# A change to a kernel

A Trainium2 kernel in Tile. Each change is traced through the code before it is run; then its result is given, and at the end why.

## The inputs

The reference program's inputs, by name, type and shape:

~~~text
L0_attn_x: float32 [2, 1024, 512]
L0_attn_Wq: float32 [512, 512]
L0_attn_bq: float32 [512]
L0_attn_Wkv: float32 [512, 128]
L0_attn_bkv: float32 [128]
L0_ffn_w1: float32 [1408, 512]
L0_ffn_w2: float32 [1408, 512]
L0_ffn_w3: float32 [512, 1408]
L1_attn_q_w: float32 [512, 512]
L1_attn_kv_w: float32 [256, 512]
L1_attn_c_w: float32 [512, 512]
L1_ffn_w_gate: float32 [512, 2048]
L1_ffn_w_up: float32 [512, 2048]
L1_ffn_w_down: float32 [2048, 512]
~~~

## The kernel

This version passes the check below. Parts that the changes do not touch are left out, as marked.

~~~python
import math
from contextlib import ExitStack
import concourse.bass as bass
import concourse.tile as tile
from concourse import mybir
from concourse.masks import make_causal_mask, make_identity
from concourse._compat import with_exitstack
F32 = mybir.dt.float32
BF16 = mybir.dt.bfloat16
F32R = mybir.dt.float32r
I32 = mybir.dt.int32
AF = mybir.ActivationFunctionType
ALU = mybir.AluOpType
AX = mybir.AxisListType
PSUM = bass.MemoryType.PSUM
P = 128
GT = 4
EPS_LN = 1e-5
@with_exitstack
def two_layer_sandwich(
    ctx: ExitStack,
    tc: tile.TileContext,
# ... lines 23 to 41 left out
):
    nc = tc.nc
    B, T, D = x.shape
    NT = B * T // P
    NG = NT // GT
    TB = T // P
    DC = D // P
    GW = GT * P
    H0 = f0_w1.shape[1]
    HC = H0 // P
    NS = f1_wd.shape[0]
    FF = NS * 4 * P
    xf = x.flatten_outer_dims().rearrange("(t p) d -> p t d", p=P)
    of = out.flatten_outer_dims().rearrange("(t p) d -> p t d", p=P)
    keep = ctx.enter_context(tc.tile_pool(name="keep", bufs=1))
    ps = ctx.enter_context(tc.tile_pool(name="ps", bufs=4, space=PSUM))
    n_o, n_ring = [0], [0]
    def ps_a(name):
        return ps.tile([P, 512], F32, tag="a", name=name)
    def ps_v(name):
        return ps.tile([P, 512], F32, tag="v", name=name, bufs=1)
    def ps_o(name):
        n_o[0] += 1
        if n_o[0] % 4 == 0:
            return ps_v(name)
        return ps.tile([P, 512], F32, tag="o", name=name, bufs=3)
    def ring(name, dtype=F32, shape=(P, 512)):
        n_ring[0] += 1
        if (n_ring[0] - 1) % 7 % 2:
            return ps.tile(list(shape), dtype, tag="o", name=name, bufs=3)
        return ps.tile(list(shape), dtype, tag="a", name=name)
    def ring8(name):
        n_ring[0] += 1
        k = (n_ring[0] - 1) % 8
        if k == 7:
            return ps_v(name)
        if k % 2:
            return ps.tile([P, 512], F32, tag="o", name=name, bufs=3)
        return ps_a(name)
    bank = [ps_a]
    ident = keep.tile([P, P], F32, tag="ident", name="ident")
    make_identity(nc, ident)
    ones = keep.tile([P, P], F32, tag="ones", name="ones")
    nc.gpsimd.memset(ones, 1.0)
    eps_t = keep.tile([P, 1], F32, tag="eps", name="eps_t")
    nc.gpsimd.memset(eps_t, EPS_LN)
    warm = keep.tile([P, 1], F32, tag="warm", name="warm")
    nc.scalar.activation(warm, eps_t, AF.Sqrt)
    x_sb = keep.tile([P, NT, D], F32, tag="x", name="x_sb")
    aw_stack, l0_stack, p0_stack = ExitStack(), ExitStack(), ExitStack()
    p0 = p0_stack.enter_context(tc.tile_pool(name="p0", bufs=1, side="right"))
    w0 = l0_stack.enter_context(tc.tile_pool(name="w0", bufs=1))
    s0 = l0_stack.enter_context(tc.tile_pool(name="s0", bufs=2))
    wq0 = p0.tile([P, DC, D], F32, tag="wq0", name="wq0")
    nc.scalar.dma_start(out=wq0, in_=a0_wq.rearrange("(c p) f -> p c f", p=P))
    wkv0 = p0.tile([P, DC, P], F32, tag="wkv0", name="wkv0")
    nc.scalar.dma_start(out=wkv0, in_=a0_wkv.rearrange("(c p) f -> p c f", p=P))
    w1 = w0.tile([P, DC, H0], F32R, tag="w1", name="w1")
    w2 = w0.tile([P, DC, H0], F32R, tag="w2", name="w2")
    w3 = w0.tile([P, HC, D], F32R, tag="w3", name="w3")
    def big(name, dtype):
        return s0.tile([P, DC * H0], dtype, tag="raw", name=name)
    def load_x(t0, t1):
        for t in range(t0, t1):
            nc.sync.dma_start(out=x_sb[:, t, :], in_=xf[:, t, :])
    def load_w(src, name):
        raw = big(f"raw_{name}", F32)
        s = src.rearrange("(c p) f -> p c f", p=P)
        n, f = s.shape[1:]
        for c in range(0, n, max(1, n // DC)):
            e = min(n, c + max(1, n // DC))
            nc.sync.dma_start(
                out=raw[:, c * f : e * f].rearrange("p (c f) -> p c f", f=f), in_=s[:, c:e, :]
            )
        return raw
    load_x(0, GT)
    bias = p0.tile([64, D + P], F32R, tag="bias", name="bias")
    ones_r = p0.tile([64, P], F32R, tag="ones_r", name="ones_r")
    braw = s0.tile([P, 2 * GW], F32, tag="hl", name="braw", bufs=4)[:64, : D + P]
    bhi = s0.tile([P, 2 * GW], F32R, tag="hl", name="bhi", bufs=4)[:64, : D + P]
# ... lines 122 to 133 left out
    def ln_stats(pool, srcs, name, roots=True):
        n = len(srcs)
        st = pool.tile([P, n, 6], F32, tag=f"st{n}", name=f"st_{name}")
        mv = pool.tile([P, n, 2], F32, tag=f"mv{n}", name=f"mv_{name}", bufs=4)
        rs = pool.tile([P, n], F32, tag=f"rs{n}", name=f"rs_{name}", bufs=4)
# ... lines 139 to 146 left out
    def inverse_root(pool, mv, n, name, rs=None):
        if rs is None:
            rs = pool.tile([P, n], F32, tag=f"rs{n}", name=f"rs_{name}", bufs=4)
        v = pool.tile([P, 2, n], F32, tag=f"nv{n}", name=f"nv_{name}", bufs=1)
        y = pool.tile([P, n], I32, tag=f"ny{n}", name=f"ny_{name}", bufs=1)
# ... lines 152 to 155 left out
        for _ in range(3):
# ... lines 157 to 160 left out
    def ln_apply(dst, src, mv, rs, k):
        nc.vector.tensor_scalar(
            dst, src, mv[:, k, 0:1], rs[:, k : k + 1], ALU.subtract, ALU.mult
        )
    def minus_mean(pool, mv, rs, n):
        nb = pool.tile([P, n], F32, tag=f"nb{n}", name=f"nb{n}", bufs=4)
        nc.vector.scalar_tensor_tensor(nb, mv[:, :, 0], -1.0, rs, ALU.mult, ALU.mult)
        return nb
    def transpose4(src, pt):
        for c in range(4):
            nc.tensor.transpose(pt[:, c * P : (c + 1) * P], src[:, c * P : (c + 1) * P], ident)
    def ln_residual(pool, src, t, name):
        mv, rs = ln_stats(pool, [src], name)
        tmp = pool.tile([P, D], F32, tag="tmp", name=f"tmp_{name}")
        ln_apply(tmp, src, mv, rs, 0)
        nc.gpsimd.tensor_tensor(x_sb[:, t, :], x_sb[:, t, :], tmp, ALU.add)
    NGRP, HPG, HD = 4, 8, 16
    NA = NGRP * HPG
    full = [P, NGRP, HPG, HD]
    ln0, scs, kvs = {}, {}, {}
    def l0_stats(g, ks=range(GT)):
        srcs = [x_sb[:, GT * g + k, :] for k in ks]
        mv, rs = ln_stats(s0, srcs, f"a0_{g}_{ks[0]}")
        for n, k in enumerate(ks):
            ln0[GT * g + k] = (mv, rs, n)
    xTs = {}
    def l0_pre(t):
        xn = s0.tile([P, D], F32, tag="xn", name=f"xna_{t}")
        ln_apply(xn, x_sb[:, t, :], *ln0.pop(t))
        pt = ps_o(f"pt_a0_{t}")
        transpose4(xn, pt)
        xTs[t] = p0.tile([P, DC, P], F32, tag="xT", name=f"xT_{t}", bufs=2)
        nc.scalar.copy(xTs[t].rearrange("p c t -> p (c t)"), pt)
    def l0_post(t):
# ... lines 195 to 200 left out
        kv = p0.tile([P, NGRP, 2, HD], F32, tag="kv", name=f"kv_{t}", bufs=NT - GT)
        nc.scalar.copy(kv.rearrange("p g s d -> p (g s d)"), pkv[:, :P])
        qk = p0.tile([P, NGRP, HPG, HD], F32, tag="qk", name=f"qk_{t}", bufs=2)
# ... lines 204 to 208 left out
        if k == 0:
            scs[g] = p0.tile([P, GT * NA, 1], F32, tag="sc", name=f"sc_{g}", bufs=NG)
# ... lines 211 to 215 left out
    def l0_softmax(g):
        sc = scs.pop(g)
        mx = p0.tile([P, GT * NA], F32, tag="mx", name=f"mx_{g}", bufs=1)
        nc.vector.tensor_reduce(mx, sc, AX.X, ALU.max)
        at = p0.tile([P, GT * NA, 1], F32, tag="at", name=f"at_{g}", bufs=1)
        nc.vector.tensor_tensor(at, sc, mx.unsqueeze(2), ALU.subtract)
        nc.scalar.activation(at, at, AF.Exp, scale=1.0 / math.sqrt(HD))
        sm = p0.tile([P, GT * NA], F32, tag="mx", name=f"sm_{g}", bufs=1)
        nc.vector.tensor_reduce(sm, at, AX.X, ALU.add)
        nc.vector.reciprocal(sm, sm)
        nc.vector.tensor_tensor(at, at, sm.unsqueeze(2), ALU.mult)
        return at
    def l0_values(g, at):
        x = Half()
        x.ao = []
        for k in range(GT):
            ao = p0.tile([P, D], F32, tag="ao", name=f"ao_{g}_{k}", bufs=GT)
# ... lines 233 to 242 left out
    def l0_add(g, x):
        for k in range(GT):
            ln_apply(x.ao[k], x.ao[k], x.mv, x.rs, k)
            xt = x_sb[:, GT * g + k, :]
            nc.gpsimd.tensor_tensor(xt, xt, x.ao[k], ALU.add)
    class Half:
        pass
    NQC = H0
    def junk_tile(name):
        return s0.tile([P, 2, GW], F32, tag="hl", name=name, bufs=4).rearrange("p s t -> p (s t)").bitcast(BF16)
    def quant_sums(raw, name):
        part = s0.tile([P, DC], F32, tag="part", name=f"part_{name}")
        for c in range(DC):
            nc.scalar.activation(
                junk_tile(f"abs_{name}_{c}")[:, :NQC], raw[:, c * NQC : (c + 1) * NQC], AF.Abs,
                accum_out=part[:, c : c + 1],
            )
        return part
    def quant_limits(part, name, pt):
        nc.tensor.matmul(pt[:, :DC], ones, part, start=True, stop=True)
        tot = s0.tile([P, 1], F32, tag="tot", name=f"tot_{name}")
        nc.vector.tensor_reduce(tot, pt[:, :DC], AX.X, ALU.add)
        th = s0.tile([P, 2], F32, tag="th", name=f"th_{name}", bufs=3)
        half = 0.5 / (P * DC * NQC)
        nc.vector.tensor_scalar(th[:, 0:1], tot, half, 0.5e-8, ALU.mult, ALU.add)
        nc.vector.tensor_scalar(th[:, 1:2], th[:, 0:1], -1.0, None, ALU.mult)
        return th
    def quant_apply(wt, raw, th, c):
        w = raw[:, c * NQC : (c + 1) * NQC]
        neg = junk_tile(f"neg_{c}")[:, :NQC]
        nc.vector.tensor_scalar(neg, w, th[:, 1:2], None, ALU.is_lt)
        nc.vector.scalar_tensor_tensor(
            wt.rearrange("p c f -> p (c f)")[:, c * NQC : (c + 1) * NQC],
            w, th[:, 0:1], neg, ALU.is_gt, ALU.subtract,
        )
    def l0_xT_stats(g):
        x = Half()
        x.g = g
        x.mv, x.rs = ln_stats(s0, [x_sb[:, GT * g + k, :] for k in range(GT)], f"f0_{g}")
        x.T = big(f"xTg_{g}", F32R)[:, : 2 * DC * GW].rearrange("p (s c t) -> p s c t", s=2, c=DC)
        x.n = {}
        return x
    def l0_xT_norm(x, k):
        x.n[k] = s0.tile([P, D], F32, tag="xn", name=f"xnf_{x.g}_{k}")
        ln_apply(x.n[k], x_sb[:, GT * x.g + k, :], x.mv, x.rs, k)
    def l0_xT(x, ks, pts):
        for k, pt in zip(ks, pts):
            transpose4(x.n.pop(k), pt)
        for k, pt in zip(ks, pts):
            src = pt.rearrange("p (c t) -> p c t", c=DC)
            cols = slice(k * P, (k + 1) * P)
            nc.scalar.copy(x.T[:, 0, :, cols], src)
            nc.vector.tensor_tensor(
                x.T[:, 1, :, cols], src, x.T[:, 0, :, cols].bitcast(F32), ALU.subtract
            )
    def l0_hidden(g, hc, xT):
# ... lines 299 to 307 left out
        h = s0.tile([P, GW], F32, tag="h", name=f"h0_{g}_{hc}")
        nc.scalar.activation(h, p1, AF.Sigmoid)
        nc.vector.tensor_tensor(h, h, p2, ALU.mult)
        hl = s0.tile([P, 2, GW], F32R, tag="hl", name=f"hl0_{g}_{hc}", bufs=4)
# ... lines 312 to 315 left out
    def l0_out(g, hc, hl):
# ... lines 317 to 324 left out
        if hc == HC - 1:
            po = pos0.pop(g)
            last = g == NG - 1
            pool = aw if last else s0
            mv, rs = ln_stats(pool, po, f"f0o_{g}")
            if last:
                nb = minus_mean(aw, mv, rs, GT)
            for k in range(GT):
                tmp = pool.tile([P, D], F32, tag="xn", name=f"tmp_{g}_{k}", bufs=2)
                if last and k % 2:
                    nc.scalar.activation(
                        tmp, po[k], AF.Identity, scale=rs[:, k : k + 1], bias=nb[:, k : k + 1]
                    )
                else:
                    ln_apply(tmp, po[k], mv, rs, k)
                xt = x_sb[:, GT * g + k, :]
                nc.gpsimd.tensor_tensor(xt, xt, tmp, ALU.add)
    NU = FF // (2 * P)
    HW = GW // 2
    dw = ctx.enter_context(tc.tile_pool(name="dw", bufs=2 * NU, space=bass.MemoryType.DRAM))
    kept, kept_down, pieces = {}, {}, []
    def left_piece(pool, tag, bufs, n, i):
        w = pool.tile([P, 8, 2, P], F32, tag=tag, name=f"wl_{n}_{i}", bufs=bufs)
        nc.sync.dma_start(
            out=w[:, 0:4].rearrange("p b c m -> p (b c m)"), in_=(f1_wg, f1_wu)[i][n]
        )
        kept[n, i] = dw.tile([P, 4, 2, P], F32, tag="kept", name=f"kept_{n}_{i}")
        a11, a12, a22, a21, s1_, s2_, s4_ = (w[:, k] for k in range(7))
        return kept[n, i], w, (
            (s1_, a21, a22, ALU.add), (s2_, s1_, a11, ALU.subtract),
            (a21, a11, a21, ALU.subtract), (s4_, a12, s2_, ALU.subtract),
        )
    def right_piece(pool, tag, bufs, S, j):
        w = pool.tile([P, 8, HW], F32, tag=tag, name=f"wr_{S}_{j}", bufs=bufs)
        nc.sync.dma_start(
            out=w[:, 0:4], in_=f1_wd[S].rearrange("p (b j d) -> p b j d", b=4, j=2)[:, :, j, :]
        )
        if j == 0:
            kept_down[S] = dw.tile([P, 4, 2, HW], F32, tag="keptd", name=f"keptd_{S}", bufs=NS)
        b11, b21, b22, b12, t1, t2, t4 = (w[:, k] for k in range(7))
        return kept_down[S][:, :, j, :], w, (
            (t1, b12, b11, ALU.subtract), (t2, b22, t1, ALU.subtract),
            (b12, b22, b12, ALU.subtract), (t4, b21, t2, ALU.subtract),
        )
# ... lines 369 to 371 left out
    def begin_piece(pool, tag, bufs):
        f, a, b = pieces.pop(0)
        begun.append(f(pool, tag, bufs, a, b))
    def end_piece(k=None):
        if begun:
            to, w, ops = begun[0]
            for op in ops if k is None else ops[k : k + 1]:
                nc.gpsimd.tensor_tensor(*op)
            if k is None or k == 3:
                nc.gpsimd.dma_start(out=to, in_=w[:, 3:7])
                begun.pop(0)
    NH, NKV, DK = 16, 4, 32
    REP = NH // NKV
    QK = D + NKV * DK
    NQ = T // GW
    dq = ctx.enter_context(
        tc.tile_pool(name="dq", bufs=B * NQ, space=bass.MemoryType.DRAM)
    )
    def transposed(src, pt, n=4):
        for c in range(n):
            nc.tensor.transpose(pt[:, c * P : (c + 1) * P], src[:, c * P : (c + 1) * P], ident)
# ... lines 393 to 396 left out
    def a1_start(b):
        st = Batch()
        st.b = b
        st.d, st.k, st.v = {}, {}, {}
        st.ln = {}
        st.oT = {}
        return st
    done = {}
    batches = {}
    def batch(b):
        if b not in batches:
            batches[b] = a1_start(b)
        return batches[b]
    def a1_stats(st, G):
        tiles = [x_sb[:, st.b * TB + G * GT + k, :] for k in range(GT)]
        mv, rs = ln_stats(aw, tiles, f"a1_{st.b}_{G}", roots=False)
        st.ln[G] = mv, rs, minus_mean(aw, mv, rs, GT)
    waiting_adds = []
    hold_adds = [False]
    def soon(f):
        if hold_adds[0]:
            waiting_adds.append(f)
        else:
            f()
    def flush():
        while waiting_adds:
            waiting_adds.pop(0)()
    def project_parts(st, i, on_act=False):
        nm = f"{st.b}_{i}"
        h = Task()
        G, ig = divmod(i, GT)
        cols = slice(ig * P, (ig + 1) * P)
        def first():
            if ig == 0:
                st.d[G] = dq.tile([2, P, NKV + 1, GW], F32, tag="dq", name=f"dq_{nm}")
                pool = aw if st.b == 0 else s1
                st.v[G] = pool.tile([P, GT, NKV * DK], F32, tag="v", name=f"v_{nm}", bufs=NQ)
                if G not in st.ln:
                    a1_stats(st, G)
            mv, rs, nb = st.ln[G]
            xn = aw.tile([P, D], F32, tag="xn", name=f"xn1_{nm}", bufs=2)
            if on_act:
                nc.scalar.activation(
                    xn, x_sb[:, st.b * TB + i, :], AF.Identity, scale=rs[:, ig : ig + 1],
                    bias=nb[:, ig : ig + 1],
                )
            else:
                ln_apply(xn, x_sb[:, st.b * TB + i, :], mv, rs, ig)
            pt = bank[0](f"pxt_{nm}")
            transposed(xn, pt)
            h.xT = aw.tile([P, DC, P], F32, tag="xT", name=f"xT1_{nm}", bufs=2)
            nc.scalar.copy(h.xT.rearrange("p c t -> p (c t)"), pt)
        def second():
# ... lines 450 to 455 left out
            for c in range(DC):
# ... lines 457 to 459 left out
                )
            nc.scalar.copy(st.v[G][:, ig, :], pkv[:, NKV * DK : 2 * NKV * DK])
            h.ra = aw.tile([P, NH + NKV, DK], F32, tag="ra", name=f"ra_{nm}", bufs=2)
            rbs = [
                aw.tile([P, NKV, DK], F32, tag="rbk", name=f"rbk_{nm}"),
                aw.tile([P, D], F32, tag="xn", name=f"rbq_{nm}", bufs=2)
                .rearrange("p (h f) -> p h f", f=DK),
            ]
            for h0, n, ps_qk, ct, sit, rb_h in (
                (NH, NKV, pkv, cos_t, sin_t, rbs[0]), (0, NH, pq, cosq_t, sinq_t, rbs[1])
            ):
                src = ps_qk[:, : n * DK].rearrange("p (h f) -> p h f", f=DK)
# ... lines 472 to 482 left out
        def third():
# ... lines 484 to 488 left out
            hi, lo = [
                aw.tile([P, NKV + 1, P], F32R, tag=f"hl{n}", name=f"hl{n}_{nm}") for n in range(2)
            ]
            for pt, c0, c1 in ((pk, NKV, NKV + 1), (pq, 0, NKV)):
                src = pt[:, : (c1 - c0) * P].rearrange("p (c t) -> p c t", t=P)
                nc.scalar.copy(hi[:, c0:c1, :], src)
# ... lines 495 to 500 left out
    with tc.manual_schedule(engines={mybir.EngineType.PE, mybir.EngineType.Pool}):
# ... lines 502 to 528 left out
        at = l0_softmax(0)
# ... lines 530 to 538 left out
        l0_post(9)
        l0_pre(11)
        quant_apply(w2, raw2, th2, 0)
        l0_post(10)
        xs = l0_xT_stats(0)
        l0_pre(12)
        quant_apply(w2, raw2, th2, 1)
        l0_post(11)
        l0_pre(13)
        quant_apply(w2, raw2, th2, 2)
        l0_post(12)
        l0_pre(14)
        quant_apply(w2, raw2, th2, 3)
        part3 = quant_sums(raw3, "w3")
        l0_post(13)
        l0_pre(15)
        l0_xT_norm(xs, 0)
        l0_xT_norm(xs, 1)
        l0_post(14)
        l0_xT(xs, (0, 1), [ps_o(f"pt_f0_{k}") for k in (0, 1)])
        l0_xT_norm(xs, 2)
        l0_xT_norm(xs, 3)
        th3 = quant_limits(part3, "w3", ps_o("psum_w3"))
        l0_post(15)
        l0_xT(xs, (2, 3), [ps_o(f"pt_f0_{k}") for k in (2, 3)])
        pend = []
        def outs(n):
            for _ in range(n):
                l0_out(*pend.pop(0))
        for g in range(NG):
            nxt = None
            for hc in range(HC):
                pend.append((g, hc, l0_hidden(g, hc, xs.T)))
                if g == 0 and hc == 0:
                    for c in range(DC):
                        quant_apply(w3, raw3, th3, c)
                if g == NG - 1 and hc == HC - 1:
                    parts[GT][1]()
                    parts[GT + 1][0]()
                    parts[GT + 1][1]()
                    parts[GT + 2][0]()
                if hc == HC - 1:
                    outs(2)
                elif hc != 2 and (g > 0 or hc > 2):
                    outs(1)
                if g + 1 < NG:
                    if hc == 2:
                        at = l0_softmax(g + 1)
                        ao = l0_values(g + 1, at)
                    if hc == 3:
                        l0_add(g + 1, ao)
                    if hc == 4:
                        nxt = l0_xT_stats(g + 1)
                    if hc in (6, 7):
                        for k in (0, 1):
                            l0_xT_norm(nxt, 2 * (hc - 6) + k)
                    if hc in (7, 8):
                        ks = (2 * (hc - 7), 2 * (hc - 7) + 1)
                        l0_xT(nxt, ks, [ps_a(f"pt_f{g + 1}_{k}") for k in ks])
                else:
                    if hc == 0:
                        for G in range(NQ):
                            a1_stats(batch(0), G)
                        parts = [project_parts(batch(0), i, on_act=i > GT + 1) for i in range(TB)]
                    if 1 <= hc <= 2 * GT:
                        if hc % 2:
                            parts[hc // 2][0]()
                            if hc > 1:
                                parts[hc // 2 - 1][2]()
                        else:
                            parts[hc // 2 - 1][1]()
                    elif hc == 2 * GT + 1:
                        parts[GT - 1][2]()
                        done[0] = GT
                        parts[GT][0]()
                step = HC * g + hc
                if step <= HC * (NG - 2) + 3:
                    if step % 3 == 2:
                        end_piece()
                    elif step % 3 == 0 and step < HC * (NG - 2) + 2:
                        begin_piece(p0, "wq0", 1)
                if g == NG - 2 and hc == 4:
                    p0_stack.close()
                    aw = aw_stack.enter_context(tc.tile_pool(name="aw", bufs=1, side="right"))
                    wq1 = aw.tile([P, DC, D], F32, tag="wq1", name="wq1")
                    wkv1 = aw.tile([P, DC, 256], F32, tag="wkv1", name="wkv1")
                    nc.sync.dma_start(out=wq1, in_=a1_wq.rearrange("(c p) f -> p c f", p=P))
                    nc.sync.dma_start(out=wkv1, in_=a1_wkv.rearrange("(c p) f -> p c f", p=P))
                    cos_t = aw.tile([P, TB, 32], F32, tag="cos", name="cos_t")
                    sin_t = aw.tile([P, TB, 32], F32, tag="sin", name="sin_t")
                    nc.sync.dma_start(out=cos_t, in_=rope_cos.rearrange("(t p) f -> p t f", p=P))
                    nc.sync.dma_start(out=sin_t, in_=rope_sin.rearrange("(t p) f -> p t f", p=P))
                    cosq_t = aw.tile([P, TB, 32], F32, tag="cosq", name="cosq_t")
                    sinq_t = aw.tile([P, TB, 32], F32, tag="sinq", name="sinq_t")
                    nc.sync.dma_start(out=cosq_t, in_=ropeq_cos.rearrange("(t p) f -> p t f", p=P))
                    nc.sync.dma_start(out=sinq_t, in_=ropeq_sin.rearrange("(t p) f -> p t f", p=P))
            xs = nxt
        outs(len(pend))
    l0_stack.close()
    at_stack = ExitStack()
    wc_pool = at_stack.enter_context(tc.tile_pool(name="wc", bufs=1))
    s1 = at_stack.enter_context(tc.tile_pool(name="s1", bufs=2))
    wc1 = wc_pool.tile([P, DC, D], F32, tag="wc1", name="wc1")
    nc.sync.dma_start(out=wc1, in_=a1_wc.rearrange("(c p) f -> p c f", p=P))
    identb = wc_pool.tile([P, P], BF16, tag="identb", name="identb")
    nc.vector.tensor_copy(identb, ident)
    cmaskb = wc_pool.tile([P, P], BF16, tag="cmaskb", name="cmaskb")
    cmask = s1.tile([P, D], F32, tag="xn", name="cmask", bufs=1)[:, :P]
    make_causal_mask(nc, cmask, mask_val=-3.0e38)
    nc.vector.tensor_copy(cmaskb, cmask)
    onesb = wc_pool.tile([P, P], BF16, tag="onesb", name="onesb")
    nc.gpsimd.memset(onesb, 1.0)
    pms = []
    for k in range(2):
        pm = wc_pool.tile([P, GT, REP, DK], BF16, tag=f"pm{k}", name=f"pm{k}")
        nc.gpsimd.memset(pm, 0.0)
        pms.append(pm)
    n_pm = 0
    def in_pieces(m, name):
        nonlocal n_pm
        pm = pms[n_pm % 2]
        n_pm += 1
        r1 = s1.tile([P, GT, REP], F32, tag="r1", name=f"r1_{name}")
        nc.vector.tensor_copy(pm[:, :, :, 0], m)
        nc.vector.tensor_tensor(r1, m, pm[:, :, :, 0], ALU.subtract)
        nc.vector.tensor_copy(pm[:, :, :, 1], r1)
        nc.vector.tensor_tensor(pm[:, :, :, 2], r1, pm[:, :, :, 1], ALU.subtract)
        return pm
    def pieces_T(pm, name):
        pt = ring(f"pmt_{name}", BF16, (P, GT, P))
        for ii in range(GT):
            nc.tensor.transpose(pt[:, ii, :], pm[:, ii, :, :].rearrange("p r f -> p (r f)"), identb)
        mT = s1.tile([P, GW], BF16, tag="mT", name=f"mT_{name}")
        nc.scalar.copy(mT, pt.rearrange("p i t -> p (i t)"))
        return mT
    def load_q(tk):
        tk.q = s1.tile([P, REP, GW], F32, tag="q4", name=f"q4_{tk.nm}", bufs=4)
        src = tk.st.d[tk.Q][:, :, tk.g, :].rearrange("s (r d) t -> s d r t", r=REP)
        for blk in range(4):
            nc.sync.dma_start(out=tk.q[blk * DK : (blk + 1) * DK], in_=src[blk % 2])
    def load_k(st, G):
        st.k[G] = s1.tile([P, NKV, GW], F32, tag="k4", name=f"k4_{st.b}_{G}", bufs=3)
        src = st.d[G][:, :, NKV, :].rearrange("s (g d) t -> s d g t", g=NKV)
        for blk in range(4):
            nc.sync.dma_start(out=st.k[G][blk * DK : (blk + 1) * DK], in_=src[blk // 2])
    def score_step(tk, ii, ch, heads):
        st, g, i = tk.st, tk.g, GT * tk.Q + ii
        k0 = ch * GW
        k1 = min(k0 + GW, (i + 1) * P)
        w = k1 - k0
        for r in heads:
            pa = ring(f"psc_{tk.nm}_{ii}_{ch}_{r}")
            nc.tensor.matmul(
                pa[:, :w], tk.q.bitcast(F32R)[:, r, ii * P : (ii + 1) * P],
                st.k[ch].bitcast(F32R)[:, g, :w],
                start=True, stop=True,
            )
            if k1 == (i + 1) * P:
                nc.tensor.matmul(
                    pa[:, w - P : w], identb, cmaskb, start=False, stop=True,
                    skip_group_check=True,
                )
            mx = tk.mx[:, ii, r, ch : ch + 1]
            nc.vector.tensor_reduce(mx, pa[:, :w], AX.X, ALU.max, negate=True)
            junk = s1.tile(
                [P, GW], BF16, tag="junk", name=f"junk_{tk.nm}_{ii}_{ch}_{r}", bufs=3
            )
            nc.scalar.activation(
                junk[:, :w], pa[:, :w], AF.Exp, bias=mx, accum_out=tk.sm[:, ii, r, ch : ch + 1]
            )
    LN2, R2 = math.log(2.0), math.sqrt(2.0)
    def minus_log(v, m, name):
        def tmp(tag, dtype=F32):
            return s1.tile([P, GT, REP], dtype, tag=tag, name=f"{tag}_{name}", bufs=1)
        vi = v.bitcast(I32)
        e, f = tmp("lge", I32), tmp("lgf", I32)
        ef, z, z2, p = tmp("lgw"), tmp("lgz"), tmp("lgy"), tmp("lgp")
        nc.vector.tensor_scalar(e, vi, 23, None, ALU.logical_shift_right)
        nc.vector.tensor_scalar(
            f, vi, 0x7FFFFF, 0x3F800000, ALU.bitwise_and, ALU.bitwise_or
        )
        fr = f.bitcast(F32)
        nc.vector.tensor_scalar(ef, e, -LN2, 126.5 * LN2, ALU.mult, ALU.add)
        nc.vector.tensor_scalar(z, fr, R2, None, ALU.add)
        nc.vector.reciprocal(z, z)
        nc.vector.scalar_tensor_tensor(z, fr, R2, z, ALU.subtract, ALU.mult)
        nc.vector.tensor_tensor(z2, z, z, ALU.mult)
        nc.vector.tensor_scalar(p, z2, 1.0 / 9.0, 1.0 / 7.0, ALU.mult, ALU.add)
        nc.vector.tensor_tensor(p, p, z2, ALU.mult)
        nc.vector.scalar_tensor_tensor(p, p, 1.0 / 5.0, z2, ALU.add, ALU.mult)
        nc.vector.scalar_tensor_tensor(p, p, 1.0 / 3.0, z2, ALU.add, ALU.mult)
        nc.vector.scalar_tensor_tensor(p, p, 1.0, z, ALU.add, ALU.mult)
        nc.vector.scalar_tensor_tensor(ef, p, -2.0, ef, ALU.mult, ALU.add)
        nc.vector.tensor_tensor(ef, ef, m, ALU.add)
        return ef
    def shifts(tk):
        m, sm = tk.mx[:, :, :, 0], tk.sm[:, :, :, 0]
        if tk.Q > 0:
            n = tk.Q + 1
            m = s1.tile([P, GT, REP], F32, tag="mfin", name=f"mfin_{tk.nm}")
            nc.vector.tensor_reduce(m, tk.mx[:, :, :, :n], AX.X, ALU.min)
            d = s1.tile([P, GT, REP, n], F32, tag="md", name=f"md_{tk.nm}")
            nc.vector.tensor_tensor(
                d, m.unsqueeze(3).to_broadcast([P, GT, REP, n]), tk.mx[:, :, :, :n], ALU.subtract
            )
            nc.scalar.activation(d, d, AF.Exp)
            nc.vector.tensor_tensor(d, d, tk.sm[:, :, :, :n], ALU.mult)
            sm = s1.tile([P, GT, REP], F32, tag="sfin", name=f"sfin_{tk.nm}")
            nc.vector.tensor_reduce(sm, d, AX.X, ALU.add)
        tk.pm = in_pieces(minus_log(sm, m, tk.nm), tk.nm)
    def maxima_T(tk):
        tk.mT = pieces_T(tk.pm, tk.nm)
    def prob_step(tk, j):
        st, g = tk.st, tk.g
        jj = j - GT * tk.Q
        c0 = max(jj, 0) * P
        pas = [ring(f"pst_{tk.nm}_{j}_{r}") for r in range(REP)]
        for r in range(REP):
            nc.tensor.matmul(
                pas[r][:, c0:],
                st.k[j // GT].bitcast(F32R)[:, g, (j % GT) * P : (j % GT + 1) * P],
                tk.q.bitcast(F32R)[:, r, c0:], start=True, stop=False,
            )
        for r in range(REP):
            rows = slice(DK * r, DK * r + DK)
            nc.tensor.matmul(
                pas[r][:, c0:], onesb[rows, :], tk.mT[rows, c0:], start=False, stop=True
            )
        for pr in range(2):
            p = s1.tile([P, 2, GW], F32, tag="pT", name=f"pT_{tk.nm}_{j}_{pr}", bufs=4)
            for e in range(2):
                nc.scalar.activation(p[:, e, c0:], pas[2 * pr + e][:, c0:], AF.Exp)
            if jj >= 0:
                nc.gpsimd.affine_select(
                    out=p[:, :, c0 : c0 + P], in_=p[:, :, c0 : c0 + P],
                    compare_op=ALU.is_ge, fill=0.0, base=0,
                    pattern=[[0, 2], [1, P]], channel_multiplier=-1,
                )
            tk.pT[j, pr] = p
    def value_step(tk, j):
        st, g = tk.st, tk.g
        c0 = max(j - GT * tk.Q, 0) * P
        last = GT * tk.Q + GT - 1
        if j == 0:
            tk.po = ps_v(f"po_{tk.nm}")
        for r in range(REP):
            nc.tensor.matmul(
                tk.po[DK * r : DK * r + DK, c0:], st.v[j // GT][:, j % GT, g * DK : (g + 1) * DK],
                tk.pT[j, r // 2][:, r % 2, c0:], start=(j == 0), stop=(j == last),
            )
        del tk.pT[j, 0], tk.pT[j, 1]
        if j == last:
            if g == 0:
                st.oT[tk.Q] = s1.tile([P, NKV, GW], F32, tag="oT", name=f"oT_{tk.nm}", bufs=1)
            nc.vector.tensor_copy(st.oT[tk.Q][:, g, :], tk.po)
    def output_parts(st, Q):
        def part(ii):
            nm = f"{st.b}_{Q}_{ii}"
            py = ring(f"py_{nm}")
            for c in range(DC):
                nc.tensor.matmul(
                    py, st.oT[Q][:, c, ii * P : (ii + 1) * P], wc1[:, c, :],
                    start=(c == 0), stop=(c == DC - 1),
                )
            mv, rs = ln_stats(s1, [py], f"y_{nm}", roots=False)
            xt = x_sb[:, st.b * TB + GT * Q + ii, :]
            tmp = s1.tile([P, D], F32, tag="xn", name=f"tmpy_{nm}", bufs=1)
            ln_apply(tmp, py, mv, rs, 0)
            soon(lambda: nc.gpsimd.tensor_tensor(xt, xt, tmp, ALU.add))
        return [lambda ii=ii: part(ii) for ii in range(GT)]
    tw = aw_stack.enter_context(tc.tile_pool(name="tw", bufs=1, side="right"))
    tasks = []
    for b in range(B):
        for Q in range(NQ):
            for g in range(NKV):
                tk = Task()
                tk.b, tk.Q, tk.g, tk.n, tk.nm = b, Q, g, len(tasks), f"{b}_{Q}_{g}"
                tk.pT = {}
                tasks.append(tk)
    due = {}
    def later(step, parts, apart=1):
        for k, f in enumerate(parts):
            due.setdefault(step + k * apart, []).append(f)
    w1a = None
    derived = {}
    def load_unit(n):
        derived[n] = []
        for i, src in enumerate((f1_wg, f1_wu)):
            pool = w1b if n % 3 == 2 else w1a
            w = pool.tile(
                [P, 7, 2, P], F32, tag="w7", name=f"w7_{n}_{i}", bufs=2 if n % 3 == 2 else 4
            )
            nc.sync.dma_start(
                out=w[:, 0:3].rearrange("p b c m -> p (b c m)"), in_=src[n % NU][:, : 6 * P]
            )
            nc.sync.dma_start(out=w[:, 3:7], in_=kept[n % NU, i])
            derived[n].append([w[:, k] for k in range(7)])
    def sides(xT, xd):
        b11, b12 = xT[:, 0:2, :HW], xT[:, 0:2, HW:]
        b21, b22 = xT[:, 2:4, :HW], xT[:, 2:4, HW:]
        nc.vector.tensor_tensor(xd[:, 0], b12, b11, ALU.subtract)
        nc.vector.tensor_tensor(xd[:, 1], b22, xd[:, 0], ALU.subtract)
        nc.vector.tensor_tensor(b12, b22, b12, ALU.subtract)
        nc.vector.tensor_tensor(xd[:, 2], b21, xd[:, 1], ALU.subtract)
        return (b11, b21, b22, xd[:, 0], xd[:, 1], b12, xd[:, 2])
    loaded = [0]
    def finish(b, i):
        done[b] = i + 1
    def load_upto(n):
        while loaded[0] < min(n, len(tasks)):
            tk = tasks[loaded[0]]
            tk.st = batch(tk.b)
            if done.get(tk.b, 0) < GT * (tk.Q + 1):
                return
            if tk.g == 0:
                load_k(tk.st, tk.Q)
            load_q(tk)
            loaded[0] += 1
    with tc.manual_schedule(engines={mybir.EngineType.PE, mybir.EngineType.Pool}):
        s_steps = [
            (tk, ii, ch)
            for tk in tasks for ii in range(GT) for ch in range(tk.Q + 1)
        ]
        t_steps = [(tk, j) for tk in tasks for j in range(GT * tk.Q + GT)]
        first, s_end, n = {}, {}, 0
        for tk in tasks:
            first[tk.n] = n
            n += GT * (tk.Q + 1)
            s_end[tk.n] = n
        pos = 0
        def scores_up_to(n, step, between=lambda: None):
            nonlocal pos
            while pos < min(n, len(s_steps)):
                tk, ii, ch = s_steps[pos]
                if ii == 0 and ch == 0:
                    load_upto(tk.n + 2)
                    assert loaded[0] > tk.n
                    tk.mx = s1.tile([P, GT, REP, NQ], F32, tag="mxs", name=f"mxs_{tk.nm}", bufs=3)
                    tk.sm = s1.tile([P, GT, REP, NQ], F32, tag="sms", name=f"sms_{tk.nm}", bufs=3)
                score_step(tk, ii, ch, range(0, 2))
                between()
                score_step(tk, ii, ch, range(2, REP))
                pos += 1
                if pos == s_end[tk.n]:
                    shifts(tk)
                    later(first[tk.n] - 1, [lambda tk=tk: maxima_T(tk)])
        RATE = 4.0 / 3.0
        def wanted(step):
            return max(
                math.ceil(
                    s_end[tk.n]
                    - RATE * max(0, first[tk.n] - min(5, 3 + tk.n // 2) - step)
                )
                for tk in tasks
            )
        load_upto(2)
        parts[GT][2]()
        finish(0, GT)
        parts[GT + 2][1]()
        parts[GT + 1][2]()
        finish(0, GT + 1)
        bank[0] = ring
        parts[GT + 3][0]()
        scores_up_to(1, -2)
        parts[GT + 3][1]()
        parts[GT + 2][2]()
        finish(0, GT + 2)
        scores_up_to(2, -2)
        parts[GT + 3][2]()
        finish(0, GT + 3)
        scores_up_to(s_end[0], -2)
        scores_up_to(wanted(-1), -1)
        for f in due.pop(-1):
            f()
        n1 = first[NQ * NKV]
        begins = [(1, i, 1+2*i) for i in range(TB)]
        for b, i, at in begins:
            hold = []
            def begin(b=b, i=i, hold=hold):
                hold.extend(project_parts(batch(b), i))
                hold[0]()
            def end(b=b, i=i, hold=hold):
                hold[2]()
                finish(b, i)
            later(at, [begin, lambda hold=hold: hold[1](), flush, end])
        for k in range(len(pieces)):
            later(2 + 4 * k, [lambda: begin_piece(tw, "w8", 2)])
            for i in range(4):
                later(4 + 4 * k + i, [lambda i=i: end_piece(i)])
        assert 4 * len(pieces) + 8 <= len(t_steps) - 3 * GT * NQ
        f1_first = Task()
        def f1_begin():
            nonlocal w1a
            aw_stack.close()
            w1a = ctx.enter_context(tc.tile_pool(name="w1a", bufs=1, side="right"))
            load_unit(0)
            load_unit(1)
            f1_first.xT = w1a.tile([P, DC, GW], F32, tag="xT", name="xTg1_0")
            f1_first.xd = w1a.tile([P, 3, 2, HW], F32, tag="xd", name="xdg1_0")
            f1_first.mv, f1_first.rs = ln_stats(s1, [x_sb[:, k, :] for k in range(GT)], "f1_0", roots=False)
        def f1_tile(k):
            xn = s1.tile([P, D], F32, tag="xn", name=f"xnf1_{k}", bufs=1)
            ln_apply(xn, x_sb[:, k, :], f1_first.mv, f1_first.rs, k)
            pt = ring(f"ptf1_{k}")
            transposed(xn, pt)
            nc.scalar.copy(
                f1_first.xT[:, :, k * P : (k + 1) * P],
                pt.rearrange("p (c t) -> p c t", c=DC),
            )
            if k == GT - 1:
                f1_first.B = sides(f1_first.xT, f1_first.xd)
        later(len(t_steps) - 3 * GT * NQ, [f1_begin])
        for k in range(GT):
            later(len(t_steps) - GT * NQ + k, [lambda k=k: f1_tile(k)])
        prev = []
        def values(step):
            if len(prev) < 2 and step < len(t_steps):
                return
            ptk, pj = prev.pop(0)
            value_step(ptk, pj)
            if pj == GT * ptk.Q + GT - 1 and ptk.g == NKV - 1:
                later(step + 1, output_parts(ptk.st, ptk.Q))
        for step, (tk, j) in enumerate(t_steps):
            hold_adds[0] = True
            prob_step(tk, j)
            flush()
            prev.append((tk, j))
            waiting = [lambda: values(step)]
            def between():
                while waiting:
                    waiting.pop()()
            scores_up_to(wanted(step), step, between)
            between()
            for f in due.pop(step, []):
                f()
        values(len(t_steps))
        while due:
            step = min(due)
            flush()
            for f in due.pop(step):
                f()
        flush()
    at_stack.close()
    w1b = ctx.enter_context(tc.tile_pool(name="w1b", bufs=1))
    s2 = ctx.enter_context(tc.tile_pool(name="s2", bufs=2))
    down = {}
    def load_down(g, S):
        w = w1b.tile([P, 7, 2, HW], F32, tag="wd7", name=f"wd7_{g}_{S}", bufs=2)
        nc.sync.dma_start(
            out=w[:, 0:3].rearrange("p b j d -> p (b j d)"), in_=f1_wd[S][:, : 3 * D]
        )
        nc.sync.dma_start(out=w[:, 3:7], in_=kept_down[S])
        down[g, S] = [w[:, k] for k in range(7)]
    chain, slots = [], [0]
    last = [None]
    def fill(items, n=6):
        chain.extend(items)
        slots[0] = n
    def choose(all=False):
        share = sum(w for w, _ in chain) / max(1, slots[0])
        slots[0] -= 1
        while chain and (all or share > 0.2):
            w, f = chain.pop(0)
            f()
            share -= w
    def product(p, a, b, first=False):
        for c in range(2):
            nc.tensor.matmul(
                p, a[:, c, :], b[:, c, :], start=(first and c == 0), stop=(c == 1),
                skip_group_check=not first,
            )
    def add(d, p):
        nc.vector.tensor_tensor(d, d, p, ALU.add)
    def f1_unit(u, nm, B, w, h, ab, then):
        b11, b21, b22, t1, t2, t3, t4 = B
        gate = w1a.tile([P, 2, GW], F32, tag="gate", name=f"gate_{nm}", bufs=2)
        p5 = w1a.tile([P, 2, HW], F32, tag="p5", name=f"p5_{nm}", bufs=1)
        hu = h.rearrange("p (i u) t -> p u i t", u=2)[:, u]
        au = ab.rearrange("p (i u) t -> p u i t", u=2)[:, u]
        dst = (gate, hu)
        prior = last[0]
        banks = {
            n: [ring8(f"p{n}1_{nm}_{i}")[:, :HW] for i in "gu"]
            for n in ("acb" if prior else "bca")
        }
        pa, pb, pc = banks["a"], banks["b"], banks["c"]
        for i in range(2):
            product(pb[i], w[i][0], b11, first=True)
            nc.scalar.copy(dst[i][:, 0, :HW], pb[i])
            product(pc[i], w[i][4], t1, first=True)
            nc.scalar.copy(p5[:, i, :], pc[i])
            if i == 0 and prior:
                prior.sigmoid()
        if prior:
            prior.multiply()
        choose()
        for i in range(2):
            product(pb[i], w[i][5], t2)
            nc.scalar.copy(dst[i][:, 0, HW:], pb[i])
            product(pa[i], w[i][1], b21, first=True)
            add(dst[i][:, 0, :HW], pa[i])
        if prior:
            prior.size()
        choose()
        for i in range(2):
            product(pb[i], w[i][3], t3)
            nc.scalar.copy(dst[i][:, 1, HW:], pb[i])
            product(pc[i], w[i][6], b22)
            add(dst[i][:, 0, HW:], pc[i])
            add(dst[i][:, 1, HW:], p5[:, i, :])
        choose()
        for i in range(2):
            product(pb[i], w[i][2], t4)
            nc.scalar.copy(dst[i][:, 1, :HW], pb[i])
        me = last[0] = Task()
        me.sigmoid = lambda: nc.scalar.activation(au, gate, AF.Sigmoid)
        def multiply():
            nc.vector.tensor_tensor(gate, gate, au, ALU.mult)
            nc.vector.tensor_tensor(hu, hu, gate, ALU.mult)
        def size():
            nc.scalar.activation(au, hu, AF.Abs)
            if u == 1:
                fill(then(choice(nm, h, ab)))
        me.multiply, me.size = multiply, size
    def f1_hidden(g, S, B, then):
        pool = w1a if S == 0 else s2
        h = pool.tile([P, 4, GW], F32, tag=f"h{S}", name=f"h1_{g}_{S}", bufs=1)
        ab = s2.tile([P, 4, GW], F32, tag="ab", name=f"ab_{g}_{S}", bufs=1)
        for u in range(2):
            n = NU * g + 2 * S + u
            if n + 2 < NU * NG:
                load_unit(n + 2)
            if S < 2 and u == 1:
                load_down(g, S)
            f1_unit(u, f"{g}_{S}_{u}", B, derived.pop(n), h, ab, then)
        return h
    def choice(nm, h, ab):
        ops = []
        def op2(us, *a):
            ops.append((us, lambda: nc.vector.tensor_tensor(*a)))
        g1 = s2.tile([P, 3, GW], BF16, tag="g1", name=f"g1_{nm}", bufs=1)
        g2 = s2.tile([P, 2, GW], BF16, tag="g2", name=f"g2_{nm}", bufs=1)
        g3 = s2.tile([P, GW], BF16, tag="g3", name=f"g3_{nm}", bufs=1)
        op2(1.8, g1, ab[:, 0:3, :], ab[:, 1:4, :], ALU.is_ge)
        op2(1.2, g2, ab[:, 0:2, :], ab[:, 2:4, :], ALU.is_ge)
        op2(0.7, g3, ab[:, 0, :], ab[:, 3, :], ALU.is_ge)
        sa = s2.tile([P, 2, GW], BF16, tag="sa", name=f"sa_{nm}", bufs=1)
        sb = s2.tile([P, 2, GW], BF16, tag="sb", name=f"sb_{nm}", bufs=1)
        op2(0.7, sa, g1[:, 0:2, :], g2, ALU.add)
        op2(0.7, sb, g1[:, 1:3, :], g2, ALU.add)
        op2(0.4, sa[:, 0, :], sa[:, 0, :], g3, ALU.add)
        op2(0.4, sa[:, 1, :], sa[:, 1, :], g1[:, 0, :], ALU.subtract)
        op2(0.4, sb[:, 0, :], g1[:, 2, :], sb[:, 0, :], ALU.subtract)
        op2(0.4, sb[:, 1, :], sb[:, 1, :], g3, ALU.add)
        for j, (s, lim, op) in enumerate((
            (sa[:, 0, :], 2.0, ALU.is_ge), (sa[:, 1, :], 1.0, ALU.is_ge),
            (sb[:, 0, :], 0.0, ALU.is_ge), (sb[:, 1, :], 1.0, ALU.is_le),
        )):
            ops.append((0.7, lambda j=j, s=s, lim=lim, op=op: nc.vector.scalar_tensor_tensor(
                h[:, j, :], s, lim, h[:, j, :], op, ALU.mult
            )))
        return ops
    sums = {}
    def token_sums(g, S, h):
        x = s2.tile([P, 3, 2, HW], F32, tag="hx", name=f"hx_{g}_{S}")
        a11, a12 = h[:, 0:2, :HW], h[:, 2:4, :HW]
        a21, a22 = h[:, 0:2, HW:], h[:, 2:4, HW:]
        sums[S] = (a11, a12, a22, a21, x[:, 0], x[:, 1], x[:, 2])
        return [
            (0.7, lambda a=a: nc.vector.tensor_tensor(*a)) for a in (
                (x[:, 0], a21, a22, ALU.add), (x[:, 1], x[:, 0], a11, ALU.subtract),
                (a21, a11, a21, ALU.subtract), (x[:, 2], a12, x[:, 1], ALU.subtract),
            )
        ]
    def run(items):
        for _, f in items:
            f()
    def f1_down(g, S, k, acc):
        a11, a12, a22, s3_, s1_, s2_, s4_ = sums[S]
        b11, b21, b22, t3, t1, t2, t4 = down[g, S]
        pairs = ((a11, b11), (s1_, t1), (a12, b21), (s2_, t2), (s4_, b22), (s3_, t3), (a22, t4))
        for m, (a, b) in enumerate(pairs):
            for j in range(2):
                start = S == 0 and j == 0 and m % 2 == 0
                nc.tensor.matmul(
                    acc[m // 2][:, m % 2 * HW : (m % 2 + 1) * HW],
                    a[:, j, k * P : (k + 1) * P], b[:, j, :],
                    start=start, stop=True, skip_group_check=not start,
                )
    def f1_collect(nm, acc):
        o = s2.tile([P, 2, GW], F32, tag="xo", name=f"o_{nm}")
        p15 = s2.tile([P, 2, HW], F32, tag="p15", name=f"p15_{nm}", bufs=1)
        e = s2.tile([P, 2, HW], F32, tag="e", name=f"e_{nm}", bufs=1)
        two = [P, 2, HW]
        def halves(t):
            return t.rearrange("p (i d) -> p i d", i=2)
# ... lines 1135 to 1144 left out
        def last_part():
            nc.vector.tensor_tensor(o[:, 1, :HW], acc[3][:, :HW], e[:, 1, :], ALU.add)
        return o, last_part
    def norm_items(srcs, nm, use):
        n = len(srcs)
        st = s2.tile([P, n, 6], F32, tag=f"st{n}", name=f"st_{nm}")
        mv = s2.tile([P, n, 2], F32, tag=f"mv{n}", name=f"mv_{nm}", bufs=4)
        def one(k):
            nc.vector.bn_stats(out=st[:, k, :], in_=srcs[k])
            nc.vector.bn_aggr(out=mv[:, k, :], in_=st[:, k, :])
        return [(0.9, lambda k=k: one(k)) for k in range(n)] + [
            (2.8, lambda: use(mv, inverse_root(s2, mv, n, nm)))
        ]
    def f1_store(g, k, collected, late, final):
        o, finish_o = collected
        def add_x(i, mv, rs):
            t = GT * g + k + 2 * i
            ln_apply(o[:, i, :], o[:, i, :], mv, rs, i)
            nc.gpsimd.tensor_tensor(x_sb[:, t, :], x_sb[:, t, :], o[:, i, :], ALU.add)
            nc.gpsimd.dma_start(out=of[:, t, :], in_=x_sb[:, t, :])
        def use(mv, rs):
            for i in range(2):
                add_x(i, mv, rs)
        if final:
            for i in range(2):
                t = GT * g + k + 2 * i
                mv, rs = ln_stats(s2, [o[:, i, :]], f"f1_{g}_{k}_{i}")
                if i == 0:
# ... lines 1173 to 1177 left out
                    eng, queue = nc.gpsimd, nc.gpsimd
                else:
                    ln_apply(o[:, 1, :], o[:, 1, :], mv, rs, 0)
                    eng, queue = nc.vector, nc.sync
# ... lines 1182 to 1188 left out
        elif g == NG - 1:
            use(*ln_stats(s2, [o[:, i, :] for i in range(2)], f"f1_{g}_{k}"))
        else:
            run(items)
    def f1_norm(g):
        tiles = [x_sb[:, GT * g + k, :] for k in range(GT)]
        pairs = [
            s2.tile([P, 2, D], F32, tag="xo", name=f"xnf1_{g}_{k}") for k in range(GT // 2)
# ... lines 1197 to 1199 left out
        def use(mv, rs):
            got.extend((rs, minus_mean(s2, mv, rs, GT)))
        def scale(k):
            rs, nb = got
            nc.scalar.activation(
                xns[k], tiles[k], AF.Identity, scale=rs[:, k : k + 1], bias=nb[:, k : k + 1]
            )
# ... lines 1207 to 1209 left out
    def f1_xT(g, xns):
        xT = w1a.tile([P, DC, GW], F32, tag="xT", name=f"xTg1_{g}")
        xd = w1a.tile([P, 3, 2, HW], F32, tag="xd", name=f"xdg1_{g}")
        for k in range(GT):
            pt = ring8(f"ptf1_{g}_{k}")
            transpose4(xns[k], pt)
            nc.scalar.copy(
                xT[:, :, k * P : (k + 1) * P], pt.rearrange("p (c t) -> p c t", c=DC)
            )
        return xT, xd
    B = f1_first.B
    E = mybir.EngineType
    with tc.manual_schedule(engines={E.PE, E.Activation, E.DVE, E.SP, E.Pool}):
        for g in range(NG):
# ... lines 1224 to 1226 left out
                def then(ops, S=S):
                    if S == 0:
                        return ops + token_sums(g, 0, hs[0])
                    if S == 1 and more:
                        return ops + norm
                    if S == 2 and more:
                        for k in range(GT):
                            ops.insert(3 * k + 3, scales[k])
                    return ops
# ... lines 1236 to 1247 left out
            if more:
                B = sides(xT, xd)
# ... lines 1250 to 1265 left out
):
# ... lines 1267 to 1269 left out
    def lay(a):
        return np.ascontiguousarray(a)
    def hidden_columns(w):
        w = np.asarray(w)
        d, f = w.shape
        return lay(w.reshape(d, f // 512, 128, 4).transpose(0, 1, 3, 2).reshape(d, f))
    def units(w):
        v = hidden_columns(w).reshape(2, 2, 128, 4, 2, 2, 128)
        v = v.transpose(3, 5, 2, 4, 0, 1, 6)
        b = [v[:, :, :, i, k] for i, k in ((0, 0), (0, 1), (1, 1), (1, 0))]
        return lay(np.stack(b, axis=3).reshape(8, 128, 1024))
    def down(w):
        v = np.asarray(w).reshape(4, 128, 2, 2, 2, 256)
        b = [v[:, :, i, :, k] for i, k in ((0, 0), (1, 0), (1, 1), (0, 1))]
        return lay(np.stack(b, axis=2).reshape(4, 128, 2048))
# ... lines 1285 to 1312 left out
    for name, a in ins.items():
        arrays[f"in_{name}"] = a
        args.append(
            nc.dram_tensor(f"in_{name}", a.shape, mybir.dt.from_np(a.dtype), kind="ExternalInput").ap()
        )
    shape = tuple(np.shape(L0_attn_x))
    args.append(nc.dram_tensor("out", shape, F32, kind="ExternalOutput").ap())
# ... lines 1320 to 1324 left out
~~~

## The check

Each version is built for the chip and then run in the instruction-level simulator with its race detector on. The run must end, and the outputs must be finite and agree with the reference within bounds. A version can fail by a data race, a semaphore race, a deadlock, NaN or inf, wrong values, a read of memory that it has not written, or a refusal by the build. The simulator fills memory that was never written with NaN and refuses most reads of bytes that still belong to an earlier tile. Tile gives a tile its slot at its first write; tiles of one tag take their slots in the order in which the code first writes them, while other ready work may be reordered; a deadlock over slots is found when the kernel is built. The race detector takes semaphore waits and drains, with what follows from them, as order. Queue order serves between TensorE's matmuls and transposes, except in the row-tile case below; on another engine it does not order a compute instruction's write after an earlier compute instruction's read, whatever the distance. It also counts as data races, when nothing orders them, two engines on one PSUM bank and 32-partition quadrant, reads included; two matmuls from different row tiles of one tiling mode into one bank and quadrant; and two Pool instructions in which different Q7 cores both read or both write the same 16 partitions, the cores being counted from each operand's start partition. A wait on an engine's compute instruction covers its earlier compute instructions. Most reads of SBUF or PSUM bytes last written under another tensor's name are refused, padding included.

## Change 1, to the kernel above

~~~diff
--- before.py
+++ after.py
@@ -677,7 +677,7 @@
         for blk in range(4):
             nc.sync.dma_start(out=tk.q[blk * DK : (blk + 1) * DK], in_=src[blk % 2])
     def load_k(st, G):
-        st.k[G] = s1.tile([P, NKV, GW], F32, tag="k4", name=f"k4_{st.b}_{G}", bufs=3)
+        st.k[G] = s1.tile([P, NKV, GW], F32, tag="k4", name=f"k4_{st.b}_{G}", bufs=4)
         src = st.d[G][:, :, NKV, :].rearrange("s (g d) t -> s d g t", g=NKV)
         for blk in range(4):
             nc.sync.dma_start(out=st.k[G][blk * DK : (blk + 1) * DK], in_=src[blk // 2])
@@ -809,7 +809,7 @@
     tw = aw_stack.enter_context(tc.tile_pool(name="tw", bufs=1, side="right"))
     tasks = []
     for b in range(B):
-        for Q in range(NQ):
+        for Q in range(NQ) if b == 0 else reversed(range(NQ)):
             for g in range(NKV):
                 tk = Task()
                 tk.b, tk.Q, tk.g, tk.n, tk.nm = b, Q, g, len(tasks), f"{b}_{Q}_{g}"
@@ -850,8 +850,9 @@
             tk.st = batch(tk.b)
             if done.get(tk.b, 0) < GT * (tk.Q + 1):
                 return
-            if tk.g == 0:
-                load_k(tk.st, tk.Q)
+            for G in range(tk.Q + 1):
+                if G not in tk.st.k:
+                    load_k(tk.st, G)
             load_q(tk)
             loaded[0] += 1
     with tc.manual_schedule(engines={mybir.EngineType.PE, mybir.EngineType.Pool}):
@@ -957,7 +958,7 @@
             ptk, pj = prev.pop(0)
             value_step(ptk, pj)
             if pj == GT * ptk.Q + GT - 1 and ptk.g == NKV - 1:
-                later(step + 1, output_parts(ptk.st, ptk.Q))
+                later(step + 1, output_parts(ptk.st, ptk.Q), 1)
         for step, (tk, j) in enumerate(t_steps):
             hold_adds[0] = True
             prob_step(tk, j)
~~~

### Trace

1. The diff, in order.
   - `load_k`: tag "k4" in pool `s1` goes from 3 to 4 buffers.
   - Task order: batch 1 now runs Q=1 before Q=0.
   - `load_upto`: loads every missing `st.k[G]` for G up to `tk.Q`, instead of only `tk.Q` at g==0.
   - `later(step + 1, output_parts(...), 1)`: the argument equals the default `apart=1`, so nothing changes.

2. Sizes. `l0_post(15)` and `parts[GT + 3]` fit NT=16, TB=8, B=2, NQ=2, D=512. Task lengths are 4,4,4,4,8,8,8,8 and then 8,8,8,8,4,4,4,4. `first` is 0,4,8,12,16,24,32,40,48,56,64,72,80,84,88,92, and there are 96 steps as before.

3. Does the extra K tile fit? It adds NKV*GW*4 = 8192 B.
   - keep: 32768+512+512+64 = 33856.
   - wc: 8192+768+2048 = 11008.
   - s1: q4 32768, k4 32768, pT 16384, oT 8192, v 4096, junk 3072, xn 2048, mT 2048, mxs and sms 768, lg tags 384, r1/mfin/md/sfin 640, visible statistics about 896, giving 104064.
   - w1a: w7 28672, xT 8192, xd 6144, gate 8192, p5 2048, h0 8192, giving 61440.
   - Sum 210368, against about 212,800: about 2,400 B remain.

   With `aw` and `tw` instead, the printed tags give 39424+544+16384 = 56352, sum 205280, leaving about 7,500 B. `second`, `third` and `ln_stats` are partly left out; a large tag there would matter. The printed lines fit, with a thin margin.

4. Are the K bytes present before use? Task 0 loads G0. Task 4 finds G0 and loads G1. Task 8 loads batch 1's G0 and G1, and task 12 finds both. Four tiles in four slots: none is recycled while `prob_step` reads `st.k[j // GT]`. Both `st.d[G]` and `st.v[G]` come from the projections.

5. Is batch 1 projected in time? Task 8 needs `done[1] >= 8`. For i=7, `begin` is at step 15 and `end` at 18. Task 7's scores start when 48-4/3(35-step) exceeds 40, at step 30, and `load_upto(9)` then loads task 8. `assert loaded[0] > tk.n` holds, with task 8's scores starting at step 38.

6. Can "q4" with 4 buffers deadlock in the fixed PE order? Task m reuses the slot of m-4. Task 12's scores start at about step 73, while task 8's probabilities end at 55. Task 15's start at about 85, while task 11's end at 79. Closed.

7. Can `pms[n_pm % 2]` be overwritten before `maxima_T` reads it? `maxima_T(m)` is traced at `first[m]-1`. For m=12 that is step 79, and task 14's `shifts` comes no earlier than 92-8=84. For m=11 it is 71, against 80 for task 13. For m=8 it is 47, against 72-11=61 for task 10. Closed.

8. "oT" has one buffer. Task 11's last value runs at step 80, and the parts land at 81 to 84. Task 12's last value at step 84 writes the new oT before the fourth part is traced. Does that lock? The copy is on DVE and waits for part 3's matmuls. PE meets those before the next `value_step` at 85, which needs the "v" bank released. PE never waits on the copy before part 3, so no cycle forms. The next batch-0 to batch-1 transition is looser: parts at 49 to 52, new oT at 56.

9. "xn" in `s1` has one buffer, and `soon` delays a part's Pool add past the next `prob_step`. An `f1_tile` traced after a part in the same step would make PE wait on an add queued behind an `affine_select` that needs later PE work. Parts are at 81 to 84 and 97 to 100, `f1_tile` at 88 to 91, and `f1_begin` at 72. No collision.

10. `aw_stack.close()` at step 72: batch 0's v tiles were last read for task 7, at step 48, and batch 1's v is in `s1`. The residual adds cover the same x tiles, each once; groups 2 and 3 are read by the last layer after all are traced. `ring` keeps rotating 4+3 banks, so its reuse distance stays seven. The statistics of `f1_first` read batch 0's Q0 tiles, whose adds are long traced.

11. Weighing. The order of keys in the softmax is unchanged per task, so values agree. The riskiest new access is task 8's paired K load, closed by `bufs=4` and `if G not in tk.st.k`. The remaining doubt is space, in lines partly left out. The forecast is a pass.

Verdict before the run: it passes the check (chance of passing: 85 in 100).

### Result

The version passed the check.

## Why change 1 passed

A near version deadlocked:

~~~text
DeadlockException: Deadlock detected!
Tile oT_1_0_0_8743 (needed by I-8744, InstTensorCopy from kernel.py::793) is waiting for a slot of tag 'oT' of pool 's1' (bufs=1); all of that tag's slots are held by oT_1_1_0_7202.
Tile po_1_0_1_8779 (needed by I-8780, InstMatmult from kernel.py::785) is waiting for a slot of tag 'v' of pool 'ps' (bufs=1); all of that tag's slots are held by po_1_0_0_8494.
If the tiles on a line above must be live at the same time, raise bufs= for their tag or give some of them another tag.
  line 1321, in kernel: with tile.TileContext(nc) as tc:
~~~

From that version to this one:

~~~diff
--- before.py
+++ after.py
@@ -913,5 +913,5 @@
             f()
         n1 = first[NQ * NKV]
-        begins = [(1, i, 2+4*i) for i in range(TB)]
+        begins = [(1, i, 1+2*i) for i in range(TB)]
         for b, i, at in begins:
             hold = []
@@ -959,5 +959,5 @@
             value_step(ptk, pj)
             if pj == GT * ptk.Q + GT - 1 and ptk.g == NKV - 1:
-                later(step + 1, output_parts(ptk.st, ptk.Q), 2)
+                later(step + 1, output_parts(ptk.st, ptk.Q), 1)
         for step, (tk, j) in enumerate(t_steps):
             hold_adds[0] = True
~~~

The riskiest place is the single "oT" slot when batch 1's long query block is followed by its short one. `reversed(range(NQ))` puts task 12, of only four steps (80 to 83), after task 11. Task 11's last value runs at step 80, so `output_parts` starts at 81. Task 12's last value runs at step 84, and its `tensor_copy` writes the new oT, whose tag has `bufs=1`.

With `later(step + 1, output_parts(ptk.st, ptk.Q), 1)` the parts fall at 81 to 84. The fourth is traced after that copy, but its matmuls precede the `value_step` of step 85 on PE. They read the old oT, the slot frees, the copy runs, and the "v" bank is released.

With a spacing of 2 the parts fall at 81, 83, 85 and 87. At step 85 PE first meets po_1_0_1, which needs the "v" bank held by po_1_0_0. That bank waits for the copy into oT_1_0_0, whose slot oT_1_1_0 holds for parts further down the PE order. The message names exactly these four tiles. The rule is from the code and message: one slot is reused only after its last reader, and `manual_schedule` fixes PE's order.

The earlier projections (`1+2*i`) are not what decides it: with `2+4*i` the last `end` is at 33, before task 8's scores at 38.

The trace in hindsight. The forecast was right. Step 8 decided it: it places the fourth part after the new oT copy but before the next `value_step` at 85.

Step 7 has three wrong counts, none changing its result. "task 14's `shifts` comes no earlier than 92-8=84": `wanted(83)` is already 92, so 83. "80 for task 13": `wanted(79)` is 88, so 79. "72-11=61 for task 10": `wanted(59)` is 72, so 59. The reads by `maxima_T` at 79, 71 and 47 still come first.

Step 3's space total rested partly on left-out lines of `second`, `third` and `ln_stats`; the pass settles that the pools fit. It also settles the K slots and the PE order in the simulator; nothing about a chip was run.

To carry over. When tasks of unequal length are reordered around a single-slot tile, place the old tile's last reader and the next tile's first write in the fixed engine order, and check that no wait on the new tile precedes that reader.
